# A change to a kernel

A Trainium2 kernel in raw Bass. Each change is traced through the code before it is run; then its result is given, and at the end why.

## The inputs

The reference program's inputs, by name, type and shape:

~~~text
L0_attn_x: float32 [4, 1024, 256]
L0_attn_wq: float32 [256, 256]
L0_attn_wk: float32 [256, 256]
L0_attn_wv: float32 [256, 256]
L0_attn_wo: float32 [256, 256]
L0_ffn_router_w: float32 [256, 8]
L0_ffn_router_b: float32 [8]
L0_ffn_w1: float32 [8, 256, 1024]
L0_ffn_b1: float32 [8, 1024]
L0_ffn_w2: float32 [8, 1024, 256]
L0_ffn_b2: float32 [8, 256]
L0_c: float32 [4, 256]
L0_wmod: float32 [256, 1536]
~~~

## The kernel

This version passes the check below. Parts that the changes do not touch are left out, as marked.

~~~python
from contextlib import ExitStack
import concourse.bass as bass
from concourse import mybir
ALU = mybir.AluOpType
ACT = mybir.ActivationFunctionType
AX = mybir.AxisListType
F32 = mybir.dt.float32
BF16 = mybir.dt.bfloat16
I32 = mybir.dt.int32
U32 = mybir.dt.uint32
P = 128
B, T, D = 4, 1024, 256
N = B * T
NT = T // P
NTALL = N // P
KD = D // P
NH, HD = 16, 16
HG = 4
NG = NH // HG
TOPK = 64
E, DFF, CAP = 8, 1024, 512
FO = DFF // P
CC = CAP // P
ROW = D + E
BIG = 1.0e30
TAKEN = -3.0e38
EPS = 1e-5
def build_kernel(nc, x, wq, wk, wv, wo, router_w, router_b, w1, b1, w2, b2, c, wmod, out):
    with ExitStack() as ctx:
        def sb(name, shape, dt=F32):
            return ctx.enter_context(nc.sbuf_tensor(name, shape, dt))
        def sem(name):
            return ctx.enter_context(nc.semaphore(name))
        out_rows = out.rearrange("b t d -> (b t) d")
        h_table = nc.dram_tensor("h_table", [N, ROW], F32, kind="Internal").ap()
        gb_table = nc.dram_tensor("gb_table", [B, D], F32, kind="Internal").ap()
        ps = ctx.enter_context(nc.psum_tensor("ps", [P, 8, 512], F32))
# ... lines 38 to 58 left out
        def sba(name, shape, dt=F32):
            return att.enter_context(nc.sbuf_tensor(name, shape, dt))
# ... lines 61 to 76 left out
        def sf(name, shape, dt=F32):
            return fst.enter_context(nc.sbuf_tensor(name, shape, dt))
        PB = 4
# ... lines 80 to 99 left out
        o_t = sf("o_t", [P, KD, T])
        qk = sf("qk", [P, NT, 2 * NH, HD])
        vv = sf("vv", [P, 2, NT, NH, HD + 1])
        k_st = sf("k_st", [P, 2, NT, HG, 2, HD])
        q_st = sf("q_st", [P, 2, NT, HG, 2, HD])
        o_tok = sf("o_tok", [P, NT, NH, HD])
        mx = sf("mx", [P, T], BF16)
        qm = sf("qm", [P, 2, T], BF16)
        over = sf("over", [P, P], BF16)
        k_not = sf("k_not", [P, T], BF16)
        minus1 = sf("minus1", [P, 1], BF16)
        left = sf("left", [P, T], BF16)
        kd = sf("kd", [P, 2, T])
        ks = sf("ks", [P, 2, P])
        qx = sf("qx", [P, 2, T])
# ... lines 115 to 131 left out
        carry = sf("carry", [P, 1])
# ... lines 133 to 151 left out
        back = sf("back", [P, P], BF16)
        part_r = sf("part_r", [P, P])
        partner = sf("partner", [P, P], BF16)
        kinds = sf("kinds", [P, P], BF16)
        TINY = 1e-30
        FAR = 2.0 ** 60
        f_const, f_ones = sem("f_const"), sem("f_ones")
        f_x, f_xr, f_xfree = (sem(n) for n in ("f_x", "f_xr", "f_xfree"))
        f_var, f_rstd, f_xhat, f_hT, f_yev, f_one, f_keep, f_cnt = (sem(n) for n in (
            "f_var", "f_rstd", "f_xhat", "f_hT", "f_yev", "f_one", "f_keep", "f_cnt"))
        f_full = [sem(f"f_full{i}") for i in range(3)]
        f_free = [sem(f"f_free{i}") for i in range(3)]
        f_mfull, f_mfree, f_stage = sem("f_mfull"), sem("f_mfree"), sem("f_stage")
        f_kp, f_cnr, f_uq, f_wk, f_pv, f_O, f_osb = (sem(n) for n in (
            "f_kp", "f_cnr", "f_uq", "f_wk", "f_pv", "f_O", "f_osb"))
# ... lines 167 to 174 left out
        UNITS = (((1, 128, 384), (3, 384, 128)), ((0, 0, 512),), ((2, 256, 256), (6, 768, 256)), ((4, 512, 512),),
                 ((0, 512, 512),), ((1, 512, 512),), ((2, 512, 512),), ((3, 512, 512),), ((5, 640, 384), (7, 896, 128)))
        NU = len(UNITS)
        GA = B * NG
        FIRST = (1, 4)
        ring_at, m_at, pv_at = {}, {}, {}
        def buf(u):
            q = ring_at[u] % 3
            return ps[:, 2 * q:2 * q + 2, :]
        def full_of(u):
            return f_full[ring_at[u] % 3], ring_at[u] // 3 + 1
        def free_of(u):
            return f_free[ring_at[u] % 3], ring_at[u] // 3 + 1
        def heads(g):
            return slice(HG * g, HG * g + HG)
        def p_of(gi, u):
            return p_buf[:, (NU * gi + u) % PB]
        def y_of(b, t):
            if b == 0 and t % 2:
                return y_abs2, y_val2, y_one2[:, :, :]
            return y_abs1[:, :, :], y_val1[:, :, :], y_one1[:, :, :]
        def h_of(b, half):
            return h_t2 if b == 0 and half else h_t[:, :, :]
        LAST = B - 1
        def norm_group(b):
            return 1 if b == LAST - 1 else 3
        def halves(b):
            return ((0,), (1,)) if b == LAST else ((0, 1),)
        def tiles_of(hs):
            return range(4 * hs[0], 4 * hs[-1] + 4)
        def y_turn(b, t):
            i = NT * b + t
            return i if b else i - 1
        def staged(kind, n):
            if n == 0:
                return 1 + (kind[0] == "Q") + 2 * int(kind[1])
            return 2 * n + 3 + (kind[0] == "Q")
        with nc.Block() as blk:
            @blk.tensor
            def _(pe):
                def begin(u):
                    i = ring_at[u] = len(ring_at)
                    if i >= 3:
                        pe.wait_ge(f_free[i % 3], i // 3)
                def m_begin(k):
                    i = m_at[k] = len(m_at)
                    if i:
                        pe.wait_ge(f_mfree, i)
                def m_drained(k):
                    pe.wait_ge(f_mfree, m_at[k] + 1)
                def turn_c():
                    m_begin(("C",))
                    pe.wait_ge(s_const, 1)
                    pe.wait_ge(f_csig, 1)
                    for k in range(KD):
                        m = pe.transpose(ps[:, 7, k * B:(k + 1) * B], c_sig[:, k * P:(k + 1) * P], ident[0:B, 0:B])
                    m.then_inc(f_mfull, 1)
                def mod_cols(o, lo, hi):
                    for m6 in range(lo * KD, hi * KD):
                        for k in range(KD):
                            m = pe.matmul(o[:, (m6 - lo * KD) * B:(m6 - lo * KD + 1) * B], wmod_sb[:, k, m6 * P:(m6 + 1) * P],
                                          c_t[:, k, :], start=k == 0, stop=k == KD - 1)
                    return m
                def first_mod():
                    m_begin(("M01",))
                    pe.wait_ge(s_mload, 16)
                    pe.wait_ge(f_ct, 1)
                    mod_cols(ps[:, 7, :], 0, 2).then_inc(f_mfull, 1)
                def other_mod():
                    u = ("MT",)
                    begin(u)
                    pe.wait_ge(s_mload2, 16)
                    mod_cols(buf(u)[:, 0, :], 2, 6).then_inc(full_of(u)[0], 1)
                def mod_as_rows():
                    u = ("MR",)
                    begin(u)
                    for bank, lo, n in ((0, 3 * D, 2 * D), (1, 5 * D, D)):
                        for k in range(KD):
                            m = pe.matmul(buf(u)[0:B, bank, 0:n], c_t[:, k, :], wmod_sb[:, k, lo:lo + n],
                                          start=k == 0, stop=k == KD - 1)
                    m.then_inc(full_of(u)[0], 1)
# ... lines 256 to 295 left out
                def zero_rank(n):
                    m_begin(("G", n))
                    pe.wait_ge(f_cnr, n + 1)
                    o = ps[:, 7, 0:P]
                    pe.matmul(o, partner[:, :], left[:, 0:P], start=True, stop=False)
                    pe.matmul(o, kinds[:, :], k_not[:, 0:P], start=False, stop=False)
                    pe.matmul(o, identb[:, :], back[:, :], start=False, stop=True).then_inc(f_mfull, 1)
                def own_key(n):
                    m_begin(("D", n))
                    pe.wait_ge(f_kp, n + 1 if n == 0 else n + 2)
                    for h in range(HG):
                        m = pe.matmul(ps[:, 7, h * P:(h + 1) * P], k_one[:, h, :], kb[:, :], start=True, stop=True)
                    m.then_inc(f_mfull, 1)
                def lost(n):
                    m_begin(("W", n))
                    pe.wait_ge(f_uq, n + 1 if n == 0 else n + 2)
                    for h in range(HG):
                        o = ps[:, 7, h * P:(h + 1) * P]
                        pe.matmul(o, lw[:, h, :], upto[:, :], start=True, stop=False)
                        m = pe.matmul(o, k_opp[:, h, :], q_has[:, :], start=False, stop=True)
                    m.then_inc(f_mfull, 1)
                def scores(gi, u):
                    par = gi % 2
                    if u == 0:
                        pe.wait_ge(f_kp, gi + 1 if gi == 0 else gi + 2)
                        pe.wait_ge(f_uq, gi + 1 if gi == 0 else gi + 2)
                    if gi == 0 and u == 2:
                        mod_as_rows()
                        pe.wait_ge(f_kp, 2)
                        pe.wait_ge(f_uq, 2)
                    for a in range(2):
                        begin(("S", gi, u, a))
                    lo = 0
                    for i, t0, w in UNITS[u]:
                        diag = t0 == P * i
                        last = (i, t0, w) == UNITS[u][-1]
                        for h in range(HG):
                            r = slice(32 * h, 32 * h + 32)
                            o = buf(("S", gi, u, h // 2))[:, h % 2, lo:lo + w]
                            key = ks[r, par, :] if i == 0 else kd[r, par, P * i:P * i + P]
                            pe.matmul(o, key, qx[r, par, t0:t0 + w], start=True, stop=False)
                        for h in range(HG):
                            r = slice(32 * h, 32 * h + 32)
                            o = buf(("S", gi, u, h // 2))[:, h % 2, lo:lo + w]
                            m = pe.matmul(o, over[r, :], qm[r, par, t0:t0 + w], start=False, stop=not diag)
                            if h % 2 and last and not diag:
                                m.then_inc(full_of(("S", gi, u, h // 2))[0], 1)
                        for h in range(HG * diag):
                            o = buf(("S", gi, u, h // 2))[:, h % 2, lo:lo + P]
                            m = pe.matmul(o, identb[:, :], late[:, :], start=False, stop=True)
                            if h % 2 and last:
                                m.then_inc(full_of(("S", gi, u, h // 2))[0], 1)
                        lo += w
                def chosen(gi, c, a):
# ... lines 350 to 357 left out
                    if c == 0:
                        for h in (2 * a, 2 * a + 1):
                            m = pe.matmul(buf(u)[:, h % 2, 0:P], take[:, :], neg_in[:, h, :], start=False, stop=True)
                    m.then_inc(full_of(u)[0], 1)
                def values(gi, u, i, c, lo, t0, w, first=False):
                    o = t0 - 512 * c
                    for h in range(HG):
                        m = pe.matmul(ps[32 * h:32 * h + HD + 1, 6, o:o + w], vv[:, (gi // NG) % 2, i, HG * (gi % NG) + h, :],
                                      p_of(gi, u)[:, h, lo:lo + w], start=first, stop=False, skip_group_check=True)
                    return m
                def pv(gi, u):
                    c = 0 if u < 3 else 1
                    for a in range(2):
                        if u in FIRST:
                            pe.wait_ge(*free_of(("Z", gi, c, a)))
                        else:
                            pe.wait_ge(*free_of(("S", gi, u, a)))
                    if gi == 0 and u == 0:
                        pe.wait_ge(f_n0, 1)
                    if u in (0, 3) and 2 * gi + c:
                        pe.wait_ge(f_osb, 2 * gi + c)
                    if u == 0:
                        values(gi, 0, 1, 0, 0, 128, 384, first=True)
                        m = values(gi, 0, 3, 0, 384, 384, 128)
                    elif u == 1:
                        values(gi, 1, 0, 0, 0, 0, 128)
                        m = values(gi, 1, 0, 0, 128, 128, 384)
                    elif u == 2:
                        m = values(gi, 2, 2, 0, 0, 256, 256)
                    elif u == 8:
                        values(gi, 8, 5, 1, 0, 640, 384)
                        m = values(gi, 8, 7, 1, 384, 896, 128)
                    else:
                        m = values(gi, u, UNITS[u][0][0], 1, 0, 512, 512, first=u == 3)
                    if u == 2:
                        pe.drain().then_inc(f_O, 1)
                        return
                    m.then_inc(f_pv, 1)
                    pv_at[gi, u] = len(pv_at) + 1
                    if u == 8:
                        pe.drain().then_inc(f_O, 1)
                def pv_late(gi):
                    values(gi, 2, 6, 1, 256, 768, 256).then_inc(f_pv, 1)
                    pv_at[gi, 2] = len(pv_at) + 1
                def turn_back(gi, c):
                    m_begin(("O", gi, c))
                    pe.wait_ge(f_osb, 2 * gi + c + 1)
                    for q in range(4):
                        m = pe.transpose(ps[:, 7, q * P:(q + 1) * P], o_sb[:, q * P:(q + 1) * P], ident[:, :])
                    m.then_inc(f_mfull, 1)
                def weights_o(b):
                    m_begin(("WO", b))
                    pe.wait_ge(f_woga, b + 1)
                    for k in range(KD):
                        for h in range(KD):
                            m = pe.transpose(ps[:, 7, k * D + h * P:k * D + (h + 1) * P], wo_ga[:, h, k * P:(k + 1) * P], ident[:, :])
                    m.then_inc(f_mfull, 1)
                def spread_mod(b):
                    m_begin(("BC", b))
                    pe.matmul(ps[:, 7, :], pick_b[:, :], mod_rows[:, 0:2 * D], start=True, stop=True).then_inc(f_mfull, 1)
                def turn_o(b, half):
                    u = ("OT", b, half)
                    begin(u)
                    pe.wait_ge(f_otok, 2 * b + half + 1)
                    for t in range(4 * half, 4 * half + 4):
                        for k in range(KD):
                            m = pe.transpose(buf(u)[:, k, (t % 4) * P:(t % 4 + 1) * P],
                                             o_tok[:, t].rearrange("p h d -> p (h d)")[:, k * P:(k + 1) * P], ident[:, :])
                    m.then_inc(full_of(u)[0], 1)
                def project_o(b, half):
                    u = ("P", b, half)
# ... lines 429 to 453 left out
                def flags():
                    m_begin(("F",))
                    pe.wait_ge(f_good, 1)
                    pe.matmul(ps[0:1, 7, 0:5], ones_f[:, 0:1], good[:, :], start=True, stop=True).then_inc(f_mfull, 1)
# ... lines 458 to 572 left out
                def load_x(b, half):
                    if b or half:
                        sp.wait_ge(f_xfree, 2 * b + half)
                    sp.dma_start(x_in[:, :, :], x_v[b, :, 4 * half:4 * half + 4]).then_inc(f_x, 16)
                def load_res(b):
                    if b:
                        sp.wait_ge(f_hout, 16 * b)
                    sp.dma_start(xr[:, :, 0:D], x_v[b]).then_inc(f_xr, 16)
                def store(b):
                    sp.wait_ge(f_x2, b + 1)
                    sp.dma_start(out_v[b], xr[:, :, 0:D]).then_inc(f_out, 16)
                def store_h(b):
                    sp.wait_ge(f_pr, b + 1)
                    sp.dma_start(h_v[b], xr[:, :, :]).then_inc(f_hout, 16)
# ... lines 587 to 624 left out
            def _(pool):
                def first_rstd(b, half):
                    ts = slice(4 * half, 4 * half + 4)
                    pool.wait_ge(f_var, 2 * b + half + 1)
                    pool.tensor_tensor(rstd[:, ts], var_e[:, ts], half_neg[:, ts], ALU.pow)
                    pool.drain().then_inc(f_rstd, 1)
                def second_rstd(b, hs):
                    ts = slice(4 * hs[0], 4 * hs[-1] + 4)
                    pool.wait_ge(f_var2, b + 1 + (b == LAST) * hs[-1])
                    pool.tensor_tensor(rstd2[:, ts], var_e2[:, ts], half_neg[:, ts], ALU.pow)
                    pool.drain().then_inc(f_rstd2, 1)
                def keep(b, t):
                    pool.wait_ge(f_one, NT * b + t + 1)
                    pool.wait_ge(*free_of(("Y", b, t)))
                    if b and t == 0:
                        pool.wait_ge(f_stage, 2 * NG * b + 2)
                    y_abs, y_val, y_one = y_of(b, t)
                    pool.tensor_tensor(qk[:, t], y_val[:, 0:2 * NH], y_one[:, 0:2 * NH], ALU.mult)
                    pool.tensor_tensor(vv[:, b % 2, t, :, 0:HD], y_val[:, 2 * NH:3 * NH], y_one[:, 2 * NH:3 * NH], ALU.mult)
                    pool.drain().then_inc(f_keep, 1)
# ... lines 645 to 656 left out
                          allow_small_or_imprecise_dtypes=True)
                pool.iota(p_col[:, :], [[0, 1]], base=0, channel_multiplier=1,
                          allow_small_or_imprecise_dtypes=True)
                pool.iota(tile_no[:, :], [[P, NTALL]], base=0, channel_multiplier=0,
                          allow_small_or_imprecise_dtypes=True)
                pool.memset(late[:, :], 0.0)
                pool.memset(over[:, :], -(1.0 + 2.0 ** -7))
                pool.memset(upto[:, :], 1.0)
                pool.memset(tie[:, :], 0.0)
                pool.memset(part_r[:, :], 0.0)
                pool.memset(y_hi[:, :], 0.0)
                pool.memset(y_lo[:, :], 1.0)
                pool.memset(y_most[:, :], 0.0)
# ... lines 670 to 682 left out
                for h in range(HG):
# ... lines 684 to 686 left out
                    pool.affine_select(part_r[:, lo:lo + HD], part_r[:, lo:lo + HD], [[-1, HD]],
                                       ALU.not_equal, 1.0, base=-lo - HD, channel_multiplier=1)
                pool.drain().then_inc(f_const, 1)
                first_rstd(0, 1)
                for t in range(NT):
                    keep(0, t)
                for k in range(15):
                    for m in range(3):
                        pool.memset(bit_u[:, k, m:m + 1], (m + 1) << (28 - 2 * k))
                    pool.memset(bit_f[:, k:k + 1], float(1 << (28 - 2 * k)))
                pool.wait_ge(s_const, 2)
                pool.affine_select(before_e[:, :], same_e[:, :], [[1, P]], ALU.is_gt, 0.0, base=0,
                                   channel_multiplier=-1)
                for b in range(B):
                    if b + 1 < B:
                        first_rstd(b + 1, 0)
                    if b:
                        second_rstd(b - 1, (0, 1))
                    if b + 1 < B:
                        for t in range(2):
                            keep(b + 1, t)
                        first_rstd(b + 1, 1)
                        for t in range(2, NT):
                            keep(b + 1, t)
                for hs in halves(LAST):
                    second_rstd(LAST, hs)
            @blk.scalar
            def _(act):
                def take_w(i):
                    act.wait_ge(*full_of(("WT", i)))
                    for w in ((0, 1), (2,))[i]:
                        act.activation(w_t[:, :, w * D:(w + 1) * D],
                                       buf(("WT", i))[:, w % 2, :].rearrange("p (k d) -> p k d", k=KD), ACT.Copy).then_inc(f_wt, 1)
                    act.drain().then_inc(free_of(("WT", i))[0], 1)
                def take_mod_cols():
                    act.wait_ge(*full_of(("MT",)))
                    act.activation(mod_t[:, 2:6, :, :], buf(("MT",))[:, 0, 0:4 * KD * B].rearrange(
                        "p (j k b) -> p j k b", j=4, k=KD), ACT.Copy).then_inc(free_of(("MT",))[0], 1)
                def take_mod_rows():
                    act.wait_ge(*full_of(("MR",)))
                    act.activation(mod_rows[:, 0:2 * D], buf(("MR",))[0:B, 0, :], ACT.Copy)
                    act.activation(g_row, buf(("MR",))[0:B, 1, 0:D], ACT.Copy).then_inc(free_of(("MR",))[0], 1)
                    act.drain().then_inc(f_mraw, 1)
                def stage_half(half):
                    act.wait_ge(f_keep, 4 * half + 4)
                    ts = slice(4 * half, 4 * half + 4)
                    for dst, lo in ((k_st, NH), (q_st, 0)):
                        for s in range(2):
                            m = act.activation(dst[:, 0, ts, :, s, :], qk[:, ts, lo:lo + HG, :], ACT.Copy)
                        m.then_inc(f_stage, 1)
# ... lines 737 to 747 left out
                def count_kept(b, t):
                    i = NT * b + t
                    act.wait_ge(f_one, i + 1)
                    y_abs, y_val, y_one = y_of(b, t)
                    act.activation(y_abs.rearrange("p h d -> p (h d)"), y_one.rearrange("p j d -> p (j d)"),
                                   ACT.Copy, accum_out=y_cnt[:, t:t + 1])
                    act.drain().then_inc(f_cnt, 1)
                def stage(n):
                    b, g = divmod(n, NG)
                    act.wait_ge(f_keep, NT * (b + 1))
                    for dst, lo in ((k_st, NH), (q_st, 0)):
                        for s in range(2):
                            m = act.activation(dst[:, n % 2, :, :, s, :], qk[:, :, lo + HG * g:lo + HG * g + HG, :], ACT.Copy)
                        m.then_inc(f_stage, 1)
                def rows(kind, n):
                    act.wait_ge(f_mfull, m_at[kind, n] + 1)
                    lo = 512 * int(kind[1])
                    if kind == "K0":
                        act.activation(ks[:, n % 2, :], ps[:, 7, 0:P], ACT.Identity, scale=sgn[:, :])
                    out_r = kd[:, n % 2, lo:lo + 512] if kind[0] == "K" else qx[:, n % 2, lo:lo + 512]
                    act.activation(out_r, ps[:, 7, :], ACT.Relu, scale=sgn[:, :]).then_inc(f_mfree, 1)
# ... lines 769 to 776 left out
                def out_bank(gi, c):
                    i = 2 * gi + c
                    act.wait_ge(f_O, i + 1)
                    if i:
                        act.wait_ge(f_mfull, m_at["O", (i - 1) // 2, (i - 1) % 2] + 1)
                    act.activation(o_sb[:, :], ps[:, 6, :], ACT.Copy).then_inc(f_osb, 1)
                def evict_t(kind, b, half):
                    u = (kind, b, half)
                    act.wait_ge(*full_of(u))
                    act.activation(o_t[:, :, 512 * half:512 * half + 512], buf(u), ACT.Copy).then_inc(free_of(u)[0], 1)
                def router_exp(b, hs):
                    ts = slice(4 * hs[0], 4 * hs[-1] + 4)
                    act.wait_ge(f_lm, b + 1 + (b == LAST) * hs[-1])
                    act.activation(logit[:, ts, :], logit[:, ts, :], ACT.Exp).then_inc(f_lexp, 1)
# ... lines 791 to 878 left out
            def _(dve):
                def m_full(k):
                    dve.wait_ge(f_mfull, m_at[k] + 1)
                def constants():
                    dve.memset(ps[:, 6, :], 0.0).then_inc(f_n0, 1)
                    dve.memset(onesz[:, :, :], 0.0)
                    dve.memset(minus1[:, :], -1.0)
                    dve.drain()
                    for h in range(HG):
                        dve.memset(onesz[32 * h:32 * h + 32, h, :], 1.0)
                    dve.wait_ge(f_const, 1)
                    dve.tensor_reduce(sgn[:, :], ident[:, :].rearrange("p (h s d) -> p s h d", s=2, d=HD)[:, 0], AX.XY, ALU.add)
                    dve.tensor_tensor(partner[:, :], part_r[:, :], ident[:, :], ALU.add)
                    dve.tensor_scalar(kinds[:, :], part_r[:, :], -16384.0, None, ALU.mult)
                    dve.tensor_scalar(take[:, :], ident[:, :], 8192.0, None, ALU.mult)
                    dve.drain()
                    dve.scalar_tensor_tensor(kinds[:, :], ident[:, :], 512.0, kinds[:, :], ALU.mult, ALU.add)
                    dve.tensor_scalar(sgn[:, :], sgn[:, :], 2.0, -1.0, ALU.mult, ALU.add)
                    dve.drain().then_inc(f_ones, 1)
                def router_constants():
                    dve.tensor_reduce(e_of_q[:, :], ident[:, :].rearrange("p (a e) -> p e a", e=E), AX.X, ALU.add)
                    dve.drain()
                    dve.tensor_copy(same_e[:, :].rearrange("p (a e) -> p a e", e=E),
                                    e_of_q[:, :].unsqueeze(1).to_broadcast([P, P // E, E]))
                    dve.drain().then_inc(s_const, 1)
                def silu():
                    dve.wait_ge(f_cexp, 1)
                    dve.tensor_scalar(c_sig, c_sig, 1.0, None, ALU.add)
                    dve.drain()
                    dve.reciprocal(c_sig, c_sig)
                    dve.drain()
                    dve.tensor_tensor(c_sig, c_sig, c_sb, ALU.mult).then_inc(f_csig, 1)
                def take_c():
                    m_full(("C",))
                    dve.tensor_copy(c_t[:, :, :], ps[:, 7, 0:KD * B].rearrange("p (k b) -> p k b", k=KD)).then_inc(f_mfree, 1)
                    dve.drain().then_inc(f_ct, 1)
                def take_first_mod():
                    m_full(("M01",))
                    n = KD * B
                    dve.tensor_copy(mod_t[:, 0, :, :].rearrange("p k b -> p (k b)"), ps[:, 7, 0:n])
                    dve.tensor_scalar(mod_t[:, 1, :, :].rearrange("p k b -> p (k b)"), ps[:, 7, n:2 * n], 1.0, None,
                                      ALU.add).then_inc(f_mfree, 1)
                    dve.drain()
# ... lines 922 to 936 left out
                def first_half_keys():
                    dve.wait_ge(f_mfree, m_at["K0", 0] + 1)
                    h = slice(0, 512)
                    dve.tensor_scalar(k_not[:, h], kd[:, 0, h], 0.0, None, ALU.is_le)
                    dve.drain()
                    dve.tensor_tensor_scan(left[:, h], k_not[:, h], minus1[:, :].to_broadcast([P, 512]), TOPK + 0.5,
                                           ALU.add, ALU.add)
                    dve.drain().then_inc(f_cnr, 1)
                    dve.tensor_tensor_scan(mx[:, h], kd[:, 0, h], kd[:, 0, h], 0.0, ALU.max, ALU.max)
                    dve.scalar_tensor_tensor(kb[:, :], k_not[:, 0:P], FAR, kd[:, 0, 0:P], ALU.mult, ALU.add)
                    dve.scalar_tensor_tensor(k_one[:, :, :], kd[:, 0, 0:P].unsqueeze(1).to_broadcast([P, HG, P]), 0.0,
                                             onesz[:, :, :], ALU.is_gt, ALU.mult)
                    dve.scalar_tensor_tensor(k_opp[:, :, :], ks[:, 0, :].unsqueeze(1).to_broadcast([P, HG, P]), 0.0,
                                             onesz[:, :, :], ALU.is_lt, ALU.mult)
                    dve.drain()
                    dve.scalar_tensor_tensor(kd[:, 0, h], k_not[:, h], -FAR, kd[:, 0, h], ALU.mult, ALU.add).then_inc(f_kp, 1)
                def first_half_queries():
                    dve.wait_ge(f_mfree, m_at["Q0", 0] + 1)
                    h = slice(0, 512)
                    dve.tensor_tensor(qm[:, 0, h], qx[:, 0, h], mx[:, h], ALU.mult)
                    dve.scalar_tensor_tensor(uq[:, h], qx[:, 0, h], 0.0, left[:, h], ALU.is_gt, ALU.mult)
                    dve.tensor_scalar(q_has[:, :], qx[:, 0, 0:P], 0.0, 1024.0, ALU.is_gt, ALU.mult)
                    dve.drain().then_inc(f_uq, 1)
                def second_half_keys():
                    dve.wait_ge(f_mfree, m_at["K1", 0] + 1)
                    h = slice(512, T)
                    dve.tensor_scalar(k_not[:, h], kd[:, 0, h], 0.0, None, ALU.is_le)
                    dve.tensor_copy(carry[:, :], left[:, 511:512])
                    dve.drain()
                    dve.tensor_tensor_scan(left[:, h], k_not[:, h], minus1[:, :].to_broadcast([P, 512]), carry[:, :],
                                           ALU.add, ALU.add)
                    dve.drain()
                    dve.tensor_copy(carry[:, :], mx[:, 511:512])
                    dve.drain()
                    dve.tensor_tensor_scan(mx[:, h], kd[:, 0, h], kd[:, 0, h], carry[:, :], ALU.max, ALU.max)
                    dve.tensor_tensor(n_lo[:, :], n_lo[:, :], left[:, T - 1:T], ALU.min)
                    dve.drain()
                    dve.scalar_tensor_tensor(kd[:, 0, h], k_not[:, h], -FAR, kd[:, 0, h], ALU.mult, ALU.add).then_inc(f_kp, 1)
                def second_half_queries():
                    dve.wait_ge(f_mfree, m_at["Q1", 0] + 1)
                    h = slice(512, T)
                    dve.tensor_tensor(qm[:, 0, h], qx[:, 0, h], mx[:, h], ALU.mult)
                    dve.scalar_tensor_tensor(uq[:, h], qx[:, 0, h], 0.0, left[:, h], ALU.is_gt, ALU.mult)
                    dve.drain().then_inc(f_uq, 1)
                def norm_stats(b, half):
                    if b:
                        dve.wait_ge(f_x, 16 * (2 * (b - 1) + half + 1))
                    else:
                        dve.wait_ge(f_x0[half], 16)
                    ts = slice(4 * half, 4 * half + 4)
                    for t in range(4):
                        dve.bn_stats(st[:, t, :], x_in[:, t, :] if b else xr[:, 4 * half + t, 0:D])
                    dve.drain()
                    for t in range(4):
                        dve.bn_aggr(mv[:, 4 * half + t, :], st[:, t, :])
                    dve.drain()
                    dve.tensor_scalar(var_e[:, ts], mv[:, ts, 1], EPS, None, ALU.add).then_inc(f_var, 1)
                def normalize(b, half):
                    dve.wait_ge(f_rstd, 2 * b + half + 1)
                    for t in range(4 * half, 4 * half + 4):
                        dve.tensor_scalar(x_in[:, t % 4, :], x_in[:, t % 4, :] if b else xr[:, t, 0:D], mv[:, t, 0:1], rstd[:, t:t + 1],
                                          ALU.subtract, ALU.mult).then_inc(f_xhat, 1)
                def modulate(b, half):
                    u = ("T", b, half)
                    dve.wait_ge(*full_of(u))
                    v = ("Y", b - 1, NT - 1 if b > 1 else 3) if half == 0 else ("Y", b, 3)
                    if b:
                        dve.wait_ge(*full_of(v))
                    for k in range(KD):
                        m = dve.tensor_scalar(h_of(b, half)[:, k, :], buf(u)[:, k, :], mod_t[:, 1, k, b:b + 1], mod_t[:, 0, k, b:b + 1],
                                              ALU.mult, ALU.add)
                    dve.drain().then_inc(free_of(u)[0], 1)
                    dve.nop().then_inc(f_hT, 1)
                    dve.nop().then_inc(f_xfree, 1)
                def one_feature(b, t):
                    i = NT * b + t
                    dve.wait_ge(f_yev, i + 1)
                    y_abs, y_val, y_one = y_of(b, t)
                    dve.tensor_reduce(y_mx[:, b % 2, t, :], y_abs, AX.X, ALU.max)
                    dve.drain()
                    if y_turn(b, t) > 0:
                        dve.wait_ge(f_keep, y_turn(b, t))
                        dve.wait_ge(f_cnt, y_turn(b, t))
                    dve.tensor_tensor(y_one, y_abs,
                                      y_mx[:, b % 2, t, :].unsqueeze(2).to_broadcast([P, 3 * NH, HD]),
                                      ALU.is_equal).then_inc(f_one, 1)
# ... lines 1023 to 1032 left out
                def key_counts(n):
                    kx = kd[:, n % 2, :]
                    dve.wait_ge(f_mfree, m_at["K1", n] + 1)
                    dve.tensor_scalar(k_not[:, :], kx, 0.0, None, ALU.is_le)
                    dve.drain()
                    dve.tensor_tensor_scan(left[:, :], k_not[:, :], minus1[:, :].to_broadcast([P, T]), TOPK + 0.5,
                                           ALU.add, ALU.add)
                    dve.drain().then_inc(f_cnr, 1)
                def keys(n):
                    par = n % 2
                    kx = kd[:, par, :]
                    dve.tensor_tensor_scan(mx[:, :], kx, kx, 0.0, ALU.max, ALU.max)
                    dve.tensor_tensor(n_lo[:, :], n_lo[:, :], left[:, T - 1:T], ALU.min)
                    dve.scalar_tensor_tensor(kb[:, :], k_not[:, 0:P], FAR, kx[:, 0:P], ALU.mult, ALU.add)
                    dve.scalar_tensor_tensor(k_one[:, :, :], kx[:, 0:P].unsqueeze(1).to_broadcast([P, HG, P]), 0.0,
                                             onesz[:, :, :], ALU.is_gt, ALU.mult)
                    dve.scalar_tensor_tensor(k_opp[:, :, :], ks[:, par, :].unsqueeze(1).to_broadcast([P, HG, P]), 0.0,
                                             onesz[:, :, :], ALU.is_lt, ALU.mult)
                    dve.drain()
                    dve.scalar_tensor_tensor(kx, k_not[:, :], -FAR, kx, ALU.mult, ALU.add).then_inc(f_kp, 1)
                def queries(n):
                    par = n % 2
                    dve.wait_ge(f_mfree, m_at["Q1", n] + 1)
                    dve.tensor_tensor(qm[:, par, :], qx[:, par, :], mx[:, :], ALU.mult)
                    dve.scalar_tensor_tensor(uq[:, :], qx[:, par, :], 0.0, left[:, :], ALU.is_gt, ALU.mult)
                    dve.tensor_scalar(q_has[:, :], qx[:, par, 0:P], 0.0, 1024.0, ALU.is_gt, ALU.mult)
                    dve.drain().then_inc(f_uq, 1)
                def zero_rank(n):
                    m_full(("G", n))
                    dve.tensor_scalar(z_rank[:, :], ps[:, 7, 0:P], 15872.0, 2.0 ** -6, ALU.add, ALU.max).then_inc(f_mfree, 1)
                    dve.drain()
                    with nc.allow_low_precision("compared with half-integers of seven bits"):
                        dve.reciprocal(wk_r[:, :], z_rank[:, :]).then_inc(f_wk, 1)
                def losers(n):
                    b, g = divmod(n, NG)
                    m_full(("D", n))
                    for h in range(HG):
                        j = NH + HG * g + h
                        m = dve.scalar_tensor_tensor(lw[:, h, :], ps[:, 7, h * P:(h + 1) * P], y_mx[:, b % 2, 0, j:j + 1],
                                                     tie[:, :], ALU.subtract, ALU.is_lt)
                    m.then_inc(f_mfree, 1)
                def negatives(n):
                    m_full(("W", n))
                    dve.tensor_tensor(neg_in[:, :, :], ps[:, 7, :].rearrange("p (h t) -> p h t", h=HG),
                                      thr_w[:, :].unsqueeze(1).to_broadcast([P, HG, P]), ALU.is_ge).then_inc(f_mfree, 1)
                def mask(gi, c, a):
                    u = ("Z", gi, c, a)
                    dve.wait_ge(*free_of(("S", gi, FIRST[c], a)))
                    dve.wait_ge(*full_of(u))
                    pb = p_of(gi, FIRST[c])[:, 2 * a:2 * a + 2, :]
                    dve.scalar_tensor_tensor(pb, buf(u), 1.0, pb, ALU.is_gt, ALU.mult).then_inc(free_of(u)[0], 1)
# ... lines 1084 to 1100 left out
                def take_weights(b):
                    m_full(("WO", b))
                    dve.tensor_copy(wo_t[:, :, :], ps[:, 7, :].rearrange("p (k d) -> p k d", k=KD)).then_inc(f_mfree, 1)
                def take_mod(b):
                    m_full(("BC", b))
                    dve.tensor_copy(bc[:, :], ps[:, 7, :]).then_inc(f_mfree, 1)
# ... lines 1107 to 1125 left out
                def last_center(half):
                    dve.drain()
                    for t in range(4):
                        dve.scalar_tensor_tensor(x_in[:, t, :], xr[:, 4 * half + t, 0:D], mv2[:, 4 * half + t, 0:1], bc[:, D:2 * D],
                                                 ALU.subtract, ALU.mult)
# ... lines 1131 to 1183 left out
                def flag():
                    m_full(("F",))
                    dve.tensor_reduce(good[0:1, 0:1], ps[0:1, 7, 0:5], AX.X, ALU.add).then_inc(f_mfree, 1)
                    dve.drain()
                    dve.tensor_scalar(bad_f[:, :], good[0:1, 0:1], 5.0 * P, None, ALU.is_lt)
# ... lines 1189 to 1194 left out
                norm_stats(0, 1)
                normalize(0, 1)
                one_feature(0, 0)
                modulate(0, 1)
                one_feature(0, 1)
                constants()
                for t in range(2, 7):
                    one_feature(0, t)
                first_half_keys()
                one_feature(0, 7)
                first_half_queries()
                zero_rank(0)
                losers(0)
                negatives(0)
                second_half_keys()
                second_half_queries()
                for gi in range(GA):
                    b, g = divmod(gi, NG)
                    n = gi + 1
                    more, pre, post = n < GA, b + 1 < B, b > 0
                    tiles = pre and g in (1, 2)
                    t0 = 4 * (g - 1)
                    if g == 0 and post:
# ... lines 1218 to 1298 left out
        def sg(name, shape, dt=F32):
            return gen.enter_context(nc.sbuf_tensor("gen_" + name, shape, dt))
# ... lines 1301 to 1445 left out
                        def turn(t):
                            pe.wait_ge(s_xhat, NT * b + t + 1)
                            for k in range(KD):
                                m = pe.transpose(ps[:, t % 2, k * P:(k + 1) * P], x_in[:, t, k * P:(k + 1) * P], ident[:, :])
                            m.then_inc(s_xT, 1)
# ... lines 1451 to 1667 left out
        WB = 4
# ... lines 1669 to 1716 left out
                def load_weights(e):
                    sp.dma_start(w1_sb[:, e % WB], w1[e].rearrange("(k p) f -> p k f", p=P)).then_inc(s_w12[e % WB], 16)
                    sp.dma_start(w2_sb[:, e % WB], w2[e].rearrange("(k p) f -> p k f", p=P)).then_inc(s_w12[e % WB], 16)
# ... lines 1720 to 1768 left out
                def turn(e):
                    pe.wait_ge(s_g[e], 16 * CC)
                    for k in range(KD):
                        for q in range(CC):
                            m = pe.transpose(ps[:, k, q * P:(q + 1) * P], tok[:, e, q, k * P:(k + 1) * P], ident[:, :])
                    m.then_inc(s_tT, 1)
# ... lines 1775 to 1851 left out
                def take_ids(e):
                    dve.wait_ge(s_ids, e + 1)
                    for q in range(CC):
                        dve.tensor_copy(ids[32 * q:32 * q + 32, e, :],
                                        ps[0:32, 7, e * 16:(e + 1) * 16].rearrange("p (c q) -> p c q", q=4)[:, :, q])
                    dve.drain().then_inc(s_idx, 1)
# ... lines 1858 to 1873 left out
                def take_turned(e):
                    dve.wait_ge(s_tT, e + 1)
                    dve.tensor_copy(tok_t[:, e % 2], ps[:, 0:2, :])
                    dve.drain().then_inc(s_tt, 1)
# ... lines 1878 to 1967 left out
_INS = ["L0_attn_x", "L0_attn_wq", "L0_attn_wk", "L0_attn_wv", "L0_attn_wo", "L0_ffn_router_w", "L0_ffn_router_b",
        "L0_ffn_w1", "L0_ffn_b1", "L0_ffn_w2", "L0_ffn_b2", "L0_c", "L0_wmod"]
_OUTS = [((B, T, D), "float32")]
def kernel(**inputs):
# ... lines 1972 to 1977 left out
    for name in _INS:
        a = _np.ascontiguousarray(inputs[name])
        arrays[f"in_{name}_dram"] = a
        args.append(nc.dram_tensor(f"in_{name}_dram", a.shape, _mybir.dt.from_np(a.dtype), kind="ExternalInput").ap())
    for i, (shape, dtype) in enumerate(_OUTS):
        dt = _mybir.dt.from_np(_np.dtype(dtype))
        args.append(nc.dram_tensor(f"out_{i}_dram", shape, dt, kind="ExternalOutput").ap())
# ... lines 1985 to 1988 left out
~~~

## The check

Each version is built for the chip and then run in the instruction-level simulator with its race detector on. The run must end, and the outputs must be finite and agree with the reference within bounds. A version can fail by a data race, a semaphore race, a deadlock, NaN or inf, wrong values, a read of memory that it has not written, or a refusal by the build. The simulator fills memory that was never written with NaN and refuses most reads of bytes that still belong to an earlier tile.

## Change 1, to the kernel above

~~~diff
--- before.py
+++ after.py
@@ -103,8 +103,11 @@
         k_st = sf("k_st", [P, 2, NT, HG, 2, HD])
         q_st = sf("q_st", [P, 2, NT, HG, 2, HD])
         o_tok = sf("o_tok", [P, NT, NH, HD])
-        mx = sf("mx", [P, T], BF16)
-        qm = sf("qm", [P, 2, T], BF16)
+        mx = sf("mx", [P, 512])
+        qm = sf("qm", [P, 2, 512], BF16)
+        k_far = sf("k_far", [P, T], BF16)
+        k_max = sf("k_max", [P, 1])
+        k_max1 = sf("k_max1", [P, 1])
         over = sf("over", [P, P], BF16)
         k_not = sf("k_not", [P, T], BF16)
         minus1 = sf("minus1", [P, 1], BF16)
@@ -155,7 +158,7 @@
         kinds = sf("kinds", [P, P], BF16)
         TINY = 1e-30
         FAR = 2.0 ** 60
-        f_const, f_ones = sem("f_const"), sem("f_ones")
+        f_const, f_ones, f_tri = sem("f_const"), sem("f_ones"), sem("f_tri")
         f_x, f_xr, f_xfree = (sem(n) for n in ("f_x", "f_xr", "f_xfree"))
         f_var, f_rstd, f_xhat, f_hT, f_yev, f_one, f_keep, f_cnt = (sem(n) for n in (
             "f_var", "f_rstd", "f_xhat", "f_hT", "f_yev", "f_one", "f_keep", "f_cnt"))
@@ -178,6 +181,9 @@
         GA = B * NG
         FIRST = (1, 4)
         ring_at, m_at, pv_at = {}, {}, {}
+        DIAG = (2, 3, 8)
+        def tri_of(gi, u):
+            return len(DIAG) * gi + DIAG.index(u) + 1
         def buf(u):
             q = ring_at[u] % 3
             return ps[:, 2 * q:2 * q + 2, :]
@@ -317,24 +323,25 @@
                 def scores(gi, u):
                     par = gi % 2
                     if u == 0:
-                        pe.wait_ge(f_kp, gi + 1 if gi == 0 else gi + 2)
-                        pe.wait_ge(f_uq, gi + 1 if gi == 0 else gi + 2)
+                        pe.wait_ge(f_kp, gi + 2)
+                        pe.wait_ge(f_uq, gi + 2)
                     if gi == 0 and u == 2:
                         mod_as_rows()
-                        pe.wait_ge(f_kp, 2)
-                        pe.wait_ge(f_uq, 2)
                     for a in range(2):
                         begin(("S", gi, u, a))
                     lo = 0
                     for i, t0, w in UNITS[u]:
-                        diag = t0 == P * i
+                        early = t0 < 512
+                        diag = early and t0 == P * i
                         last = (i, t0, w) == UNITS[u][-1]
                         for h in range(HG):
                             r = slice(32 * h, 32 * h + 32)
                             o = buf(("S", gi, u, h // 2))[:, h % 2, lo:lo + w]
                             key = ks[r, par, :] if i == 0 else kd[r, par, P * i:P * i + P]
-                            pe.matmul(o, key, qx[r, par, t0:t0 + w], start=True, stop=False)
-                        for h in range(HG):
+                            m = pe.matmul(o, key, qx[r, par, t0:t0 + w], start=True, stop=not early)
+                            if h % 2 and last and not early:
+                                m.then_inc(full_of(("S", gi, u, h // 2))[0], 1)
+                        for h in range(HG * early):
                             r = slice(32 * h, 32 * h + 32)
                             o = buf(("S", gi, u, h // 2))[:, h % 2, lo:lo + w]
                             m = pe.matmul(o, over[r, :], qm[r, par, t0:t0 + w], start=False, stop=not diag)
@@ -367,10 +374,12 @@
                     return m
                 def pv(gi, u):
                     c = 0 if u < 3 else 1
+                    if u in (3, 8):
+                        pe.wait_ge(f_tri, tri_of(gi, u))
                     for a in range(2):
                         if u in FIRST:
                             pe.wait_ge(*free_of(("Z", gi, c, a)))
-                        else:
+                        elif u not in (3, 8):
                             pe.wait_ge(*free_of(("S", gi, u, a)))
                     if gi == 0 and u == 0:
                         pe.wait_ge(f_n0, 1)
@@ -397,6 +406,7 @@
                     if u == 8:
                         pe.drain().then_inc(f_O, 1)
                 def pv_late(gi):
+                    pe.wait_ge(f_tri, tri_of(gi, 2))
                     values(gi, 2, 6, 1, 256, 768, 256).then_inc(f_pv, 1)
                     pv_at[gi, 2] = len(pv_at) + 1
                 def turn_back(gi, c):
@@ -633,6 +643,16 @@
                     pool.wait_ge(f_var2, b + 1 + (b == LAST) * hs[-1])
                     pool.tensor_tensor(rstd2[:, ts], var_e2[:, ts], half_neg[:, ts], ALU.pow)
                     pool.drain().then_inc(f_rstd2, 1)
+                def tri(gi, u):
+                    for a in range(2):
+                        pool.wait_ge(*free_of(("S", gi, u, a)))
+                    lo = 0
+                    for i, t0, w in UNITS[u]:
+                        if t0 == P * i and t0 >= 512:
+                            p = p_of(gi, u)[:, :, lo:lo + P]
+                            m = pool.affine_select(p, p, [[0, HG], [1, P]], ALU.is_ge, 0.0, base=0, channel_multiplier=-1)
+                        lo += w
+                    m.then_inc(f_tri, 1)
                 def keep(b, t):
                     pool.wait_ge(f_one, NT * b + t + 1)
                     pool.wait_ge(*free_of(("Y", b, t)))
@@ -660,7 +680,7 @@
                 pool.iota(tile_no[:, :], [[P, NTALL]], base=0, channel_multiplier=0,
                           allow_small_or_imprecise_dtypes=True)
                 pool.memset(late[:, :], 0.0)
-                pool.memset(over[:, :], -(1.0 + 2.0 ** -7))
+                pool.memset(over[:, :], -(1.0 - 2.0 ** -7))
                 pool.memset(upto[:, :], 1.0)
                 pool.memset(tie[:, :], 0.0)
                 pool.memset(part_r[:, :], 0.0)
@@ -697,17 +717,27 @@
                 pool.wait_ge(s_const, 2)
                 pool.affine_select(before_e[:, :], same_e[:, :], [[1, P]], ALU.is_gt, 0.0, base=0,
                                    channel_multiplier=-1)
-                for b in range(B):
-                    if b + 1 < B:
+                for gi in range(GA):
+                    b, g = divmod(gi, NG)
+                    pre, post = b + 1 < B, b > 0
+                    tiles = pre and g in (1, 2)
+                    t0 = 4 * (g - 1)
+                    if g == 1 and post:
+                        second_rstd(b - 1, (0, 1))
+                    if g == 0 and pre:
                         first_rstd(b + 1, 0)
-                    if b:
-                        second_rstd(b - 1, (0, 1))
-                    if b + 1 < B:
-                        for t in range(2):
-                            keep(b + 1, t)
+                    if tiles:
+                        keep(b + 1, t0)
+                    tri(gi, 2)
+                    tri(gi, 3)
+                    if tiles:
+                        keep(b + 1, t0 + 1)
+                    if g == 1 and pre:
                         first_rstd(b + 1, 1)
-                        for t in range(2, NT):
-                            keep(b + 1, t)
+                    if tiles:
+                        keep(b + 1, t0 + 2)
+                        keep(b + 1, t0 + 3)
+                    tri(gi, 8)
                 for hs in halves(LAST):
                     second_rstd(LAST, hs)
             @blk.scalar
@@ -942,18 +972,17 @@
                     dve.tensor_tensor_scan(left[:, h], k_not[:, h], minus1[:, :].to_broadcast([P, 512]), TOPK + 0.5,
                                            ALU.add, ALU.add)
                     dve.drain().then_inc(f_cnr, 1)
-                    dve.tensor_tensor_scan(mx[:, h], kd[:, 0, h], kd[:, 0, h], 0.0, ALU.max, ALU.max)
+                    dve.tensor_tensor_scan(mx[:, :], kd[:, 0, h], kd[:, 0, h], 0.0, ALU.max, ALU.max)
+                    dve.tensor_scalar(k_far[:, h], k_not[:, h], -FAR, None, ALU.mult)
                     dve.scalar_tensor_tensor(kb[:, :], k_not[:, 0:P], FAR, kd[:, 0, 0:P], ALU.mult, ALU.add)
                     dve.scalar_tensor_tensor(k_one[:, :, :], kd[:, 0, 0:P].unsqueeze(1).to_broadcast([P, HG, P]), 0.0,
                                              onesz[:, :, :], ALU.is_gt, ALU.mult)
                     dve.scalar_tensor_tensor(k_opp[:, :, :], ks[:, 0, :].unsqueeze(1).to_broadcast([P, HG, P]), 0.0,
                                              onesz[:, :, :], ALU.is_lt, ALU.mult)
-                    dve.drain()
-                    dve.scalar_tensor_tensor(kd[:, 0, h], k_not[:, h], -FAR, kd[:, 0, h], ALU.mult, ALU.add).then_inc(f_kp, 1)
+                    dve.drain().then_inc(f_kp, 1)
                 def first_half_queries():
                     dve.wait_ge(f_mfree, m_at["Q0", 0] + 1)
                     h = slice(0, 512)
-                    dve.tensor_tensor(qm[:, 0, h], qx[:, 0, h], mx[:, h], ALU.mult)
                     dve.scalar_tensor_tensor(uq[:, h], qx[:, 0, h], 0.0, left[:, h], ALU.is_gt, ALU.mult)
                     dve.tensor_scalar(q_has[:, :], qx[:, 0, 0:P], 0.0, 1024.0, ALU.is_gt, ALU.mult)
                     dve.drain().then_inc(f_uq, 1)
@@ -966,16 +995,18 @@
                     dve.tensor_tensor_scan(left[:, h], k_not[:, h], minus1[:, :].to_broadcast([P, 512]), carry[:, :],
                                            ALU.add, ALU.add)
                     dve.drain()
-                    dve.tensor_copy(carry[:, :], mx[:, 511:512])
-                    dve.drain()
-                    dve.tensor_tensor_scan(mx[:, h], kd[:, 0, h], kd[:, 0, h], carry[:, :], ALU.max, ALU.max)
+                    dve.tensor_reduce(k_max1[:, :], kd[:, 0, h], AX.X, ALU.max)
+                    dve.tensor_scalar(k_far[:, h], k_not[:, h], -FAR, None, ALU.mult)
                     dve.tensor_tensor(n_lo[:, :], n_lo[:, :], left[:, T - 1:T], ALU.min)
                     dve.drain()
-                    dve.scalar_tensor_tensor(kd[:, 0, h], k_not[:, h], -FAR, kd[:, 0, h], ALU.mult, ALU.add).then_inc(f_kp, 1)
+                    dve.tensor_tensor(k_max[:, :], mx[:, 511:512], k_max1[:, :], ALU.max)
+                    dve.drain()
+                    dve.tensor_scalar(ks[:, 0, :], ks[:, 0, :], k_max[:, :], None, ALU.subtract)
+                    dve.scalar_tensor_tensor(kd[:, 0, :], kd[:, 0, :], k_max[:, :], k_far[:, :], ALU.subtract, ALU.add).then_inc(f_kp, 1)
+                    dve.scalar_tensor_tensor(qm[:, 0, :], mx[:, :], k_max[:, :], qx[:, 0, 0:512], ALU.subtract, ALU.mult)
                 def second_half_queries():
                     dve.wait_ge(f_mfree, m_at["Q1", 0] + 1)
                     h = slice(512, T)
-                    dve.tensor_tensor(qm[:, 0, h], qx[:, 0, h], mx[:, h], ALU.mult)
                     dve.scalar_tensor_tensor(uq[:, h], qx[:, 0, h], 0.0, left[:, h], ALU.is_gt, ALU.mult)
                     dve.drain().then_inc(f_uq, 1)
                 def norm_stats(b, half):
@@ -1041,7 +1072,9 @@
                 def keys(n):
                     par = n % 2
                     kx = kd[:, par, :]
-                    dve.tensor_tensor_scan(mx[:, :], kx, kx, 0.0, ALU.max, ALU.max)
+                    dve.tensor_tensor_scan(mx[:, :], kx[:, 0:512], kx[:, 0:512], 0.0, ALU.max, ALU.max)
+                    dve.tensor_reduce(k_max1[:, :], kx[:, 512:T], AX.X, ALU.max)
+                    dve.tensor_scalar(k_far[:, :], k_not[:, :], -FAR, None, ALU.mult)
                     dve.tensor_tensor(n_lo[:, :], n_lo[:, :], left[:, T - 1:T], ALU.min)
                     dve.scalar_tensor_tensor(kb[:, :], k_not[:, 0:P], FAR, kx[:, 0:P], ALU.mult, ALU.add)
                     dve.scalar_tensor_tensor(k_one[:, :, :], kx[:, 0:P].unsqueeze(1).to_broadcast([P, HG, P]), 0.0,
@@ -1049,11 +1082,14 @@
                     dve.scalar_tensor_tensor(k_opp[:, :, :], ks[:, par, :].unsqueeze(1).to_broadcast([P, HG, P]), 0.0,
                                              onesz[:, :, :], ALU.is_lt, ALU.mult)
                     dve.drain()
-                    dve.scalar_tensor_tensor(kx, k_not[:, :], -FAR, kx, ALU.mult, ALU.add).then_inc(f_kp, 1)
+                    dve.tensor_tensor(k_max[:, :], mx[:, 511:512], k_max1[:, :], ALU.max)
+                    dve.drain()
+                    dve.tensor_scalar(ks[:, par, :], ks[:, par, :], k_max[:, :], None, ALU.subtract)
+                    dve.scalar_tensor_tensor(kx, kx, k_max[:, :], k_far[:, :], ALU.subtract, ALU.add).then_inc(f_kp, 1)
                 def queries(n):
                     par = n % 2
                     dve.wait_ge(f_mfree, m_at["Q1", n] + 1)
-                    dve.tensor_tensor(qm[:, par, :], qx[:, par, :], mx[:, :], ALU.mult)
+                    dve.scalar_tensor_tensor(qm[:, par, :], mx[:, :], k_max[:, :], qx[:, par, 0:512], ALU.subtract, ALU.mult)
                     dve.scalar_tensor_tensor(uq[:, :], qx[:, par, :], 0.0, left[:, :], ALU.is_gt, ALU.mult)
                     dve.tensor_scalar(q_has[:, :], qx[:, par, 0:P], 0.0, 1024.0, ALU.is_gt, ALU.mult)
                     dve.drain().then_inc(f_uq, 1)
@@ -1198,16 +1234,15 @@
                 modulate(0, 1)
                 one_feature(0, 1)
                 constants()
-                for t in range(2, 7):
+                for t in range(2, NT):
                     one_feature(0, t)
                 first_half_keys()
-                one_feature(0, 7)
                 first_half_queries()
                 zero_rank(0)
                 losers(0)
-                negatives(0)
                 second_half_keys()
                 second_half_queries()
+                negatives(0)
                 for gi in range(GA):
                     b, g = divmod(gi, NG)
                     n = gi + 1
~~~

### Trace

1. Hunks in order.
 - Buffers: `mx` becomes fp32 [P, 512], `qm` [P, 2, 512] BF16. New are `k_far` [P, T] BF16, `k_max` and `k_max1` [P, 1].
 - New semaphore `f_tri`, with `DIAG` and `tri_of`.
 - `scores`: waits become `gi + 2` for every gi; late columns (t0 >= 512) get one matmul only, with no `over` or `late` term.
 - `pv`: units 3 and 8 wait on `f_tri`; `pv_late` waits for unit 2.
 - Pool: new `tri` uses `affine_select` on `p_buf`; `over` becomes -(1 - 2^-7); the main loop runs per gi.
 - DVE: `first_half_keys`, `second_half_keys`, the queries, `keys` and `queries` now form keys minus `k_max`.
 - DVE prologue: `one_feature(0, 7)` moves before `first_half_keys`, `negatives(0)` after `second_half_queries`.

2. Space per partition. `mx` was 1024×2 = 2048 B and is 512×4 = 2048 B. `qm` falls from 4096 to 2048. `k_far` adds 2048, the two scalars 8 plus any padding. Net growth is a few bytes to some tens, so no total is needed.

3. Is the arithmetic still softmax? For t0 < 512, the first matmul gives q·(k − kmax) and the second adds −(1 − 2^-7)·q·(mx − kmax). The sum is q·(k − mx) + 2^-7·q·(mx − kmax). Since mx <= kmax and k <= mx for causal keys, both parts are at most 0, up to the BF16 rounding of `qm`, at most about 2^-9 relative and covered by the 2^-7 slack. The shift is the same for every key of a query, so it cancels. 127/128 fits BF16. With the old sign, −(1 + 2^-7), the sum would have gone above zero, so the constant follows the new form.

4. Late queries: the score is q·(k − kmax), with kmax taken over all 1024 keys, so an unmasked future key still gives an exponent at most 0 and exp cannot overflow. Could underflow empty the denominator? That needs q·kmax very large; tile 0 keys use `ks` without `k_far`, so their scores stay at about −q·kmax. The scale inside exps is left out; nothing printed makes it extreme.
 Keys of other features get `k_far` = −2^60, exact in BF16, and where qx is 0 the product is 0, not NaN.

5. PSUM groups in `scores`. u=2 has (2,256,256), early and diagonal: start, then `over` with stop=False, then `late` with stop=True. Next (6,768,256): `start=True, stop=not early` gives stop=True, and `last` holds, so h=1 increments full for a=0 and h=3 for a=1. u=3 and u=4 to u=8 increment there as well. u=0 and u=1 end in the `diag` loop. Each S buffer gets exactly one increment. The early part of u=2 was issued earlier, and the Trainium skill's tensor engine page says matmuls complete in program order.

6. `qm` indexing: `qm[r, par, t0:t0 + w]` runs only for early columns. The largest end is 384 + 128 = 512, or 0 + 512 for u=1, inside the new size.

7. The triangle. In `tri`, u=2 skips (2,256,256) since 256 < 512, moves lo to 256 and selects columns 256:384 for tile 6. u=3 selects 0:128. u=8 selects 0:128 (tile 5) and 384:512 (tile 7). The value is j − p, kept where >= 0, which is query >= key with zero fill elsewhere. Pattern [[0, HG], [1, P]] matches the [P, 4, 128] slice. Pool touches SBUF only. Every late diagonal tile 4 to 7 is covered.

8. `f_tri` counts. gi=0: units 2, 3, 8 give 1, 2, 3. gi=7: 22, 23, 24. gi=15: 46, 47, 48. Pool issues them in that order for each gi, and only Pool increments. For u=8 the increment sits on the second select; each Pool core serves its own partitions in order, and the completion waits for all cores, so the first select is done too.

9. Does PE read `p` before Pool has finished? `pv(gi, 3)` and `pv(gi, 8)` wait for `f_tri`, and Pool waited for both S frees before selecting, so the exp writes are covered transitively. `pv(gi, 2)` reads only columns 0:256 and keeps the S wait, while Pool rewrites 256:384: disjoint. `pv_late` waits for `tri_of(gi, 2)`. Slot reuse after PB=4 units follows PE's `f_pv`, which now comes after the select. The reuse wait in exps is left out. DVE masks units 1 and 4 only, so no two engines modify one slice.

10. DVE hazards in `keys`. `k_max1`, `mx` and `k_far` are written, then drained; `k_max` is written, then drained; then `ks`, `kx` and later `qm` read it. `k_opp` reads the old `ks` and `kb` the old `kx` before the first drain. The increment of `f_kp` is on the last key write, after `ks` in a strict FIFO. `queries` writes `qm` before the drain that raises `f_uq`, for which `scores` waits.

11. gi=0. `first_half_keys` drains and raises `f_kp` to 1, which `own_key(0)` needs. `second_half_keys` defines `k_far[:, 512:]`, `k_max`, the new kd and `qm`, then `second_half_queries` drains to `f_uq` = 2. qx's first half was waited for through Q0. Scores at u=0 wait for 2 and 2, so nothing unwritten is read, and the removed u=2 waits are implied.

12. Could `negatives(0)` deadlock? Bank 7 is a serial channel: `m_begin` waits until every earlier use is freed. If PE placed W0 before K1, `second_half_keys` would wait for K1 while W0 waited for `negatives(0)`, behind it. If K1 and Q1 come before W0, the new order drains them in turn (ACT rows free K1 and Q1). PE's call order is in left-out lines, and the diff does not alter it. Likewise `scores(0, 0)` now needs K1 and Q1 issued first, and `one_feature(0, 7)` needs its Y tile before G. These stay unresolved by printed lines.

13. Pool loop. At gi = 4b + 1 it runs second_rstd(b − 1), keep(b + 1, 0), tri 2, tri 3, keep 1, first_rstd(b + 1, 1), keep 2, keep 3, tri 8. Could second_rstd block tri? Formerly it preceded keep(b + 1, 0), and `one_feature(b + 1, 1)` waits for `f_keep` 8(b + 1) + 1, so for b=1 and 2 `f_var2` already arrived by then. Its position relative to pv(gi, 3) is left out. keep(b + 1, 0) also needs `f_stage` 8(b + 1) + 2, thus stage(4b + 3), which the old order already demanded in the same group. `tiles` and `t0` copy the DVE loop. At gi=0 the order is first_rstd(1, 0), then tri; norm_stats is left out in the DVE loop. No cycle is shown.

14. Weighing. Data, counts, shapes and values close. The remaining risk is a cycle in hidden issue orders, of bank 7 in the prologue or of Pool between keep and tri. The riskiest new access is Pool's in-place select on `p_buf`, closed by `pe.wait_ge(f_tri, tri_of(gi, u))` and the same wait in `pv_late`. A pass is the forecast; a deadlock is the likeliest alternative.

Verdict before the run: it passes the check (chance of passing: 68 in 100).

### Result

The version passed the check. It also gave the right result on a Trainium2 chip.

## Why change 1 passed

A near version failed with a data race:

~~~text
RaceCondition: Single-core race (core 0)
READ(mx) without proper synchronization with prior op WRITE(mx) which is DVE instruction #130, but this READ is only synchronized with DVE instructions through #123.
Prior Instruction I-6877 : DVE TensorScalarPtr out=[dt.float32@mx_set:[[512, 128], [1, 512]]] in=[dt.float32@kd_set+1024:[[2048, 128], [1, 512]], 0, dt.float32@kd_set+1024:[[2048, 128], [1, 512]]] op0=AluOpType.max reverse0=False op1=AluOpType.max reverse1=False apply_transpose=False is_tensor_scalar_addr=False is_scalar_tensor_tensor=True is_tensor_tensor_scan=True negate_second_output=False 
[cut]
~~~

From that version to this one:

~~~diff
--- before.py
+++ after.py
@@ -1082,4 +1082,5 @@
                     dve.scalar_tensor_tensor(k_opp[:, :, :], ks[:, par, :].unsqueeze(1).to_broadcast([P, HG, P]), 0.0,
                                              onesz[:, :, :], ALU.is_lt, ALU.mult)
+                    dve.drain()
                     dve.tensor_tensor(k_max[:, :], mx[:, 511:512], k_max1[:, :], ALU.max)
                     dve.drain()
~~~

The tightest place is `keys(n)`. `mx[:, :]` is written by `tensor_tensor_scan` and `k_max1` by `tensor_reduce`; then `tensor_tensor(k_max[:, :], mx[:, 511:512], k_max1[:, :], ALU.max)` reads both on the same engine. `dve.drain()` after `k_opp` lies between them. A second drain orders `k_max` before the `ks` and `kx` updates.

The near version lacks just that first drain. Its message names the pair: the scan, DVE instruction #130, writes `mx`, and a later read of `mx` is synchronized only through #123. The offset `kd_set+1024` is parity 1, so `keys(n)` with an odd n. The `k_max` line is likely the reader, since restoring the drain before it clears the run; the message is cut before the reader's text.

The rule comes from the message: the checker does not count issue order on DVE as order for a write and a later read. The Trainium skill's Vector engine page likewise says a same-engine read-after-write is not safe by its flush, yet adds that one intervening DVE op removed the measured staleness. Six operations stand between here, so harm to the near version on a chip is unclear and not run. In the kernel before the change that drain preceded the in-place `kx` write.

The trace in hindsight. The forecast was right. Step 10 decided it: "`mx` and `k_far` are written, then drained", with `k_max` drained in turn. Step 3 is false: BF16 rounding is not "at most about 2^-9 relative" but up to about 2^-8, still below the 2^-7 slack. Step 1 is too loose: `first_half_keys` and the two half-query routines do not use `k_max`; for gi=0 the subtraction is in `second_half_keys`. Steps 12 and 13 rested on left-out issue orders; the run settles that neither bank 7 nor Pool deadlocks. Step 4's doubt about underflow rested on a scale in left-out exps; the check and the chip both gave right values for these inputs. Step 9 left slot reuse in exps open, and the race detector found none.

To carry over. When a change adds a DVE instruction that reads what earlier DVE instructions of the same routine wrote, find the drain or semaphore wait between each write and that read; operations in between do not satisfy this race detector.
